# A change to a kernel

A Trainium2 kernel in Tile. Each change is traced through the code before it is run; then its result is given, and at the end why.

## The inputs

From the reference program:

~~~python
kernel_name = 'mk_adj_ffn_d2_adj_256_076f19'
~~~

The reference program's inputs, by name, type and shape:

~~~text
x: float32 [2708, 256]
adj: float32 [2708, 2708]
L0_gnn_weight: float32 [256, 256]
L0_gnn_conv_weight1: float32 [256, 1]
L0_gnn_conv_weight2: float32 [256, 1]
L0_gnn_bias: float32 [256]
L0_ffn_ln1_w: float32 [256]
L0_ffn_ln2_w: float32 [256]
L0_ffn_wq: float32 [256, 256]
L0_ffn_wk: float32 [128, 256]
L0_ffn_wv: float32 [128, 256]
L0_ffn_wo: float32 [256, 256]
L0_ffn_router_w: float32 [8, 256]
L0_ffn_w1: float32 [8, 682, 256]
L0_ffn_w2: float32 [8, 256, 682]
L0_ffn_w3: float32 [8, 682, 256]
L1_gnn_W: float32 [256, 256]
L1_gnn_b: float32 [256]
L1_gnn_S: float32 [512]
L1_ffn_router_w: float32 [8, 256]
L1_ffn_w1: float32 [8, 682, 256]
L1_ffn_w2: float32 [8, 256, 682]
L1_ffn_w3: float32 [8, 682, 256]
~~~

## The kernel

This version passes the check below. Parts that the changes do not touch are left out, as marked.

~~~python
from contextlib import ExitStack, contextmanager
import numpy as np
import concourse.bass as bass
import concourse.tile as tile
from concourse import mybir
from concourse._compat import with_exitstack
from concourse.masks import make_causal_mask, make_identity
F32 = mybir.dt.float32
AF = mybir.ActivationFunctionType
ALU = mybir.AluOpType
AX = mybir.AxisListType
I32 = mybir.dt.int32
# ... lines 13 to 15 left out
PSUM = bass.MemoryType.PSUM
P = 128
# ... lines 18 to 20 left out
NT = (N + P - 1) // P
GW = 512
GROUPS = [(c, min(GW, N - c)) for c in range(0, N, GW)]
NH, NKV, HD = 4, 2, 64
NREP = NH // NKV
HA = HD + 1
NE = 8
HID = 682
NHC = (HID + P - 1) // P
HH = HID // 2
NF = HID // P
REST = HID - NF * P
HIGH = 64
# ... lines 34 to 39 stand in the diff
LATE, LATE_T = ((7, 3), (7, 4)), 10
FLAGS = len(EARLY[0]) + len(EARLY[1]) + 1
CAP = (NT + 1) * P
HALF = NT * P // 2
ROW = 268
NS = (2 * N + NE * (P - 1)) // P
NEG = -1e30
BOUND = 400.0
SLOPE = 0.01
SBOUND = 30.0
WBOUND = 10.0
# ... lines 51 to 57 left out
class Plan:
# ... lines 59 to 66 left out
    def add(self, engine, length, run, needs=(), take=(), give=(), rank=0.0, lands=0.0):
        step = dict(engine=engine, length=length, run=run, needs=[n for n in needs if n is not None],
                    take=take, give=give, rank=rank, lands=lands, end=None)
        self.steps.append(step)
        return step
    def start(self, step, clock):
        at = clock.get(step["engine"], 0.0)
        for n in step["needs"]:
            if n["end"] is None:
# ... lines 76 to 92 left out
    def issue(self, behind=0.0):
        clock, left = {}, list(self.steps)
        while left:
            can = [(at, s) for s in left for at in [self.start(s, clock)] if at is not None]
# ... lines 97 to 106 left out
            for name in step["take"]:
                self.free[name].sort()
                self.free[name].pop(0)
            for name in step["give"]:
                self.free[name].append(step["end"] + self.HOP)
# ... lines 112 to 116 left out
def adj_ffn_kernel(ctx, tc, x, adj, vecs, bias_rows, tab, w_gnn0, w_gnn1, wqkv, wo,
                   r0, r1, w1_0, w3_0, w2_0, w1_1, w3_1, w2_1, out):
    nc = tc.nc
    const = ctx.enter_context(tc.tile_pool(name="const", bufs=1))
    resid = ctx.enter_context(tc.tile_pool(name="resid", bufs=1))
    small = ctx.enter_context(tc.tile_pool(name="small", bufs=4))
# ... lines 123 to 126 left out
    def row_tiles(name):
        with tc.tile_pool(name=name, bufs=2) as pool:
            rowp.append(pool)
            yield
            rowp.pop()
    XR = resid.tile([P, NT, ROW], F32, name="XR")
    nc.gpsimd.memset(XR[:, :, C + 1 + NE:], 0.0)
    wg, wx = [], []
    for i in range(2):
        wx.append(const.tile([P, KC, C + 2 * i], F32, name=f"wg{i}"))
        wg.append(wx[i][:, :, :C])
    vec = const.tile([P, 14], F32, name="vec")
    brow = const.tile([P, 2, C], F32, name="brow")
    rw = [const.tile([P, KC, NE], F32, name=f"rw{i}") for i in range(2)]
    nc.scalar.dma_start(out=wg[0], in_=w_gnn0.rearrange("(k p) c -> p k c", p=P))
    nc.scalar.dma_start(out=vec, in_=vecs)
    def load_rest():
        nc.scalar.dma_start(out=brow.rearrange("p a c -> p (a c)"), in_=bias_rows.to_broadcast([P, 2 * C]))
        for t, r in zip(rw, (r0, r1)):
            nc.scalar.dma_start(out=t, in_=r.rearrange("(k p) e -> p k e", p=P))
# ... lines 147 to 152 stand in the diff
    nc.gpsimd.memset(mhalf, -0.5)
    two_eps = const.tile([P, 2, 2], F32, name="two_eps")
    for i, (a, b) in enumerate(((1.0, 1e-5), (1.0 + 1e-6, 1e-11))):
        nc.gpsimd.memset(two_eps[:, 0, i:i + 1], a)
        nc.gpsimd.memset(two_eps[:, 1, i:i + 1], b)
    rev = const.tile([P, NE], F32, name="rev")
    nc.gpsimd.iota(rev, pattern=[[-1, NE]], base=NE, channel_multiplier=0,
                   allow_small_or_imprecise_dtypes=True)
    def ramp(name, shape, pattern, base=0, mult=0):
        t = const.tile(shape, F32, name=name)
        nc.gpsimd.iota(t, pattern=pattern, base=base, channel_multiplier=mult,
# ... lines 164 to 172 left out
    tail = const.tile([P, 1], F32, name="tail")
    nc.vector.tensor_scalar(tail, pidx, float(rows(NT - 1)), None, ALU.is_lt)
    allones = const.tile([P, P], F32, name="allones")
    nc.gpsimd.memset(allones, 1.0)
    before = ramp("before", [P, P], [[1, P]], 0, -1)
    nc.vector.tensor_scalar(before, before, 0.0, None, ALU.is_gt)
    hsum = const.tile([P, NT + 1, NE], F32, name="hsum")
    nc.vector.memset(hsum, 0.0)
    nc.vector.tensor_copy(hsum[0:1, 0, :], part[0:1])
    hots = const.tile([P, NT, 2, NE], F32, name="hots")
    hot = const.tile([P, NT, NE], F32, name="hot")
    below = const.tile([P, NT, NE], F32, name="below")
    expo = const.tile([P, NT, NE], F32, name="expo")
    second_best = const.tile([P, 2, NT], F32, name="second_best")
    place = const.tile([P, NT, 2], I32, name="place")
    spacer = const.tile([1, 1], F32, name="spacer")
    meansq = const.tile([P, 3, NT], F32, name="meansq")
    rw0 = const.tile([P, KC, NE], F32, name="rwn")
    none = const.tile([P, ROW], F32, name="none")
# ... lines 192 to 215 left out
    def transpose_row(dst, src, r, psum, weight=None):
        pt = psum.tile([P, KC, P], F32, tag="tr", name="pt")
        for k in range(KC):
            nc.tensor.transpose(pt[:, k, :r], src[:r, k * P:(k + 1) * P], ident[:r, :r])
        if weight is None:
# ... lines 221 to 236 left out
    wsb = const.tile([P, KC, P], F32, name="wsb")
    shift = const.tile([P, 1], F32, name="shift")
    wnorm = const.tile([P, 1], F32, name="wnorm")
    def weight_folds(add, pool, tile_, needs, rank):
        fold = small.tile([P, 2, KC], F32, name="fold", bufs=1)
        for w, col in ((wg[0], V_C1), (wg[1], V_SS)):
            v = {}
            def turn(w=w, v=v):
                v["pt"] = tile_().rearrange("p (k i c) -> p k i c", k=KC, i=KC)
                for k in range(KC):
                    for i in range(KC):
                        nc.tensor.transpose(v["pt"][:, k, i, :], w[:, i, k * P:(k + 1) * P], ident)
# ... lines 249 to 284 left out
    def route(add, tiles, ready, copied, cleared, layer, XB, xs, pool, turn_tile, turn_bank, gate_tile, gate_bank, rank):
# ... lines 286 to 325 left out
        def keep(pair):
# ... lines 327 to 408 left out
    def some_blocks(add, layer, blocks, fetched, needs, weights, xs, acc, new, named, rank):
        joins = []
        for k, (e, j, before) in enumerate(blocks):
            v = dict(xt=fetched[k])
            we = weights(e)
            names = dict(named, up=named["up"][k % len(named["up"])])
            def fetch(e=e, j=j, v=v):
                row = e * CAP + j * P
                after_all(nc.sync.dma_start(out=v["xt"], in_=xs[row:row + P, :]), xs)
# ... lines 418 to 421 left out
            def back(v=v):
                v["xT"] = new["xT"]()
                for c in range(KC):
                    to, of = v["xT"][:, c, :], v["pt"][:, c * P:(c + 1) * P]
# ... lines 426 to 429 left out
            def up(part, k=k, v=v, we=we):
                if part == 0:
                    v["up"] = new["up"](k)
                to = v["up"][part]
                if part < 2:
                    ws = [(we[part], n, P) for n in range(NF - 1)]
                else:
                    ws = [(we[0], NF - 1, P), (we[1], NF - 1, P), (we[2], 0, HIGH + REST)]
                for i, (w, n, wide) in enumerate(ws):
                    for c in range(KC):
                        nc.tensor.matmul(to[:wide, i * P:(i + 1) * P], w[:, c, n * P:n * P + wide], v["xT"][:, c, :],
                                         start=(c == 0), stop=(c == KC - 1))
# ... lines 442 to 452 left out
                nc.vector.tensor_tensor(v["hT"][:, :m, :], v["sl"][:, :m, :], b.rearrange("p (n c) -> p n c", c=P), ALU.mult)
                nc.vector.tensor_tensor(v["hT"][:, m, :], v["sl"][:, m, :], rest[:, P:2 * P], ALU.mult)
                nc.vector.tensor_tensor(v["hT"][:REST, NF, :], v["sl"][:REST, NF, :], rest[:REST, 2 * P:3 * P], ALU.mult)
# ... lines 456 to 462 left out
                nc.vector.tensor_scalar(v["ys"], v["y"][:, :C], v["xt"][:, C + 1 + e:C + 2 + e], None, ALU.mult)
# ... lines 464 to 489 left out
    def gnn(X, layer):
        v_src, v_dst = ((V_C1, V_C2), (V_SS, V_SD))[layer]
        w = wg[layer]
        with ExitStack() as s:
            s.enter_context(row_tiles(f"grow{layer}"))
            keep = s.enter_context(tc.tile_pool(name=f"gkeep{layer}", bufs=1))
# ... lines 496 to 504 left out
            with tc.tile_pool(name=f"gprep{layer}", bufs=1) as prep, \
                    tc.tile_pool(name=f"gps{layer}", bufs=2, space=PSUM) as ps:
                xnT = prep.tile([P, KC, N], F32, name="xnT")
                hT = prep.tile([P, KC, N], F32, name="hT")
# ... lines 509 to 550 left out
            with tc.tile_pool(name=f"gwork{layer}", bufs=3) as work, \
                    tc.tile_pool(name=f"gpt{layer}", bufs=4) as ptp, \
                    tc.tile_pool(name=f"gps2{layer}", bufs=3, space=PSUM) as ps, \
                    tc.tile_pool(name=f"gpo{layer}", bufs=2, space=PSUM) as pso:
# ... lines 555 to 615 left out
                nxt = softmax_row(0, ahead[0])
                for t in range(NT):
# ... lines 618 to 620 left out
                    if t + 1 < NT:
                        nxt = softmax_row(t + 1, ahead[t + 1])
# ... lines 623 to 635 left out
    def first(X, XB, norms, tops, hd, mb, xs, acc, arena, load_weights):
        W2 = NREP * P
        NQK = (NH + NKV) * HD
        with ExitStack() as s:
            ap = s.enter_context(tc.tile_pool(name="attn", bufs=1))
            af = s.enter_context(tc.tile_pool(name="af", bufs=2))
            adjp = s.enter_context(tc.tile_pool(name="adjf", bufs=3))
            ab = s.enter_context(tc.tile_pool(name="ab", bufs=2))
# ... lines 644 to 706 left out
            def project(t0):
# ... lines 708 to 727 left out
                def back():
                    v["xT"] = ab.tile([P, 2, NREP, P], F32, tag="yT", name="xTt").rearrange("p a b c -> p (a b) c")
# ... lines 730 to 768 left out
            def tile_in(t):
# ... lines 770 to 793 left out
                def fetch():
                    nc.gpsimd.indirect_dma_start(
                        out=xt, out_offset=None, in_=hd[:, :],
                        in_offset=bass.IndirectOffsetOnAxis(ap=v["ix"][:r, 0:1].bitcast(I32), axis=0),
                        compute_op=ALU.add)
# ... lines 799 to 813 left out
                    v["hT"] = af.tile([P, KC, P], F32, tag="hT", name="hTt", bufs=3)
# ... lines 815 to 838 left out
                def keep():
# ... lines 840 to 1016 left out
            early_blocks(add, 0, scored + weights, sent,
                         lambda e: weights_at(arena[:, e * WE:(e + 1) * WE]), xs[0], acc,
                         dict(mm=mm_tile, xT=lambda: af.tile([P, KC, P], F32, tag="hT", name="xTs", bufs=3),
                              up=up_banks, sl=chunks, hT=chunks,
                              ys=lambda: af.tile([P, C], F32, tag="xg", name="ys", bufs=3)),
# ... lines 1022 to 1031 left out
    def attention_any(X, XB):
        with ExitStack() as s:
            s.enter_context(row_tiles("arow"))
            ap = s.enter_context(tc.tile_pool(name="attn", bufs=1))
# ... lines 1036 to 1051 left out
            with tc.tile_pool(name="af", bufs=2) as af, \
                    tc.tile_pool(name="afp", bufs=1, space=PSUM) as afp, \
                    tc.tile_pool(name="afs", bufs=3, space=PSUM) as afs:
                tb = af.tile([P, NT, 2 * HD], F32, name="tb", bufs=1)
                nc.scalar.dma_start(out=tb, in_=tab.rearrange("p (t d) -> p t d", t=NT))
                wq_sb = af.tile([P, KC, 2 * C], F32, name="wq_sb", bufs=1)
                nc.scalar.dma_start(out=wq_sb, in_=wqkv.rearrange("(k p) d -> p k d", p=P))
                def front(t):
# ... lines 1060 to 1063 left out
                    hT = af.tile([P, KC, P], F32, tag="hT", name="hTt")
# ... lines 1065 to 1078 left out
                    for i in range(NH):
                        nc.tensor.transpose(pqT[:, i, :r], qk[:r, i, :], ident[:r, :r])
                    nc.scalar.copy(qT[:, t, :, :r], pqT[:, :, :r])
                    pkT = afp.tile([HA, NKV, P], F32, tag="pkT", name="pkT")
                    for i in range(NKV):
                        nc.tensor.transpose(pkT[:, i, :r], qk[:r, NH + i, :], ident[:r, :r])
                    nc.scalar.copy(kT[:, :, t * P:t * P + r], pkT[:, :, :r])
                def row_max(t):
# ... lines 1087 to 1090 left out
                    for i in range(NH):
                        for n, (c0, wd) in enumerate(chunks):
# ... lines 1093 to 1102 left out
                    for i in range(NH):
                        nc.tensor.transpose(pm[:, i, :r], nm[:r, i:i + 1], ident[:r, :r])
# ... lines 1105 to 1110 left out
            with tc.tile_pool(name="ab", bufs=2) as ab, \
                    tc.tile_pool(name="abe", bufs=4) as abe, \
                    tc.tile_pool(name="abs", bufs=3, space=PSUM) as abs_, \
                    tc.tile_pool(name="abo", bufs=2, space=PSUM) as abo, \
                    tc.tile_pool(name="abm", bufs=1, space=PSUM) as abm:
                W2 = NREP * P
                for t0 in range(0, NT, 2):
                    yT = ab.tile([HA, NKV, 2, NREP, P], F32, tag="yT", name="yT")
                    for g in range(NKV):
# ... lines 1120 to 1125 left out
                        for sb in range(nb):
# ... lines 1127 to 1140 left out
                            if last is not None:
# ... lines 1142 to 1158 left out
                        nc.vector.tensor_tensor(XB[:r, t, :], pw[:r], XB[:r, t, :], ALU.add)
                        nc.gpsimd.tensor_tensor(out=X[:r, t, :], in0=X[:r, t, :], in1=XB[:r, t, :], op=ALU.add)
    def second(X, XB, xs0, x1, x2, sd, mb, xs, arena, load_weights):
        groups = [range(i, min(i + GI, NT)) for i in range(0, NT, GI)]
        F = C + 1
        with ExitStack() as s:
            keep = s.enter_context(tc.tile_pool(name="skeep", bufs=1))
            work = s.enter_context(tc.tile_pool(name="swork", bufs=3))
            maskp = s.enter_context(tc.tile_pool(name="smask", bufs=1))
            pso = s.enter_context(tc.tile_pool(name="spo", bufs=GI, space=PSUM))
            psm = s.enter_context(tc.tile_pool(name="spm", bufs=2, space=PSUM))
# ... lines 1170 to 1177 stand in the diff
            assert side[0] == "mk0" and GI // 2 * NT * P <= 2 * WE
            by_tile = mks[0].rearrange("p j i -> p (j i)").rearrange("p (i j c) -> p i j c", i=GI, j=NT)
            plan = Plan(mm=2, mv=4, xn=3, xT=3, E=3, PT=3, po=GI, mk0=1, mk1=1, z=2, rT=1)
            add = plan.add
            made, normed, got = [], [], []
            def prepare(t):
                r = rows(t)
                v = {}
                rank = t / 2 - 5.0
                bank = "po" if t < 8 else "mm"
# ... lines 1188 to 1198 left out
                def turn():
                    v["pt"] = pt = (pso if bank == "po" else psm).tile([P, 4, P], F32, tag=bank, name="pt")
                    for k in range(KC):
                        nc.tensor.transpose(pt[:, k, :r], v["xn"][:r, k * P:(k + 1) * P], ident[:r, :r])
                def back():
                    v["xT"] = work.tile([P, KC, P], F32, tag="xT", name="xTs")
                    nc.scalar.copy(v["xT"][:, :, :r], v["pt"][:, :KC, :r])
                def times():
                    v["pn"] = pn = psm.tile([P, 4 * P], F32, tag="mm", name="pn")
                    for k in range(KC):
                        nc.tensor.matmul(pn[:r, :C + 2], v["xT"][:, k, :r], wx[1][:, k, :],
                                         start=(k == 0), stop=(k == KC - 1))
                    for k in range(KC):
                        nc.tensor.matmul(pn[:, 3 * P:3 * P + r], wsb[:, k, :], v["xT"][:, k, :r],
# ... lines 1213 to 1224 left out
                a = add("ACT", 0.4, back, [a], take=["xT"], give=[bank], rank=rank)
                a = add("PE", 1.3, times, [a], take=["mm"], give=["xT"], rank=rank)
                b = add("DVE", 0.3, parts, [a], rank=rank)
                made.append(add("ACT", 0.9, features, [a, b], give=["mm"], rank=rank))
# ... lines 1229 to 1232 left out
            new = dict(mm=bank, xT=lambda: work.tile([P, KC, P], F32, tag="xT", name="xTs"),
                       up=lambda k: [pso.tile([P, 4 * P], F32, tag="po", name="up") for _ in range(3)],
                       sl=chunks("E"), hT=chunks("PT"), ys=lambda: work.tile([P, C], F32, tag="xn", name="ys"))
            named = dict(mm="mm", xT="xT", up=[["po"] * 3], sl="E", hT="PT", ys="xn")
            loads, late, ends = [], [], (2, 7, LATE_T, NT - 1)
            for a, b in zip((0,) + ends, ends):
                loads.append(add("SP", 0.45 * (b - a), lambda a=a, b=b: nc.sync.dma_start(
                    out=X[:, a:b, :], in_=x1[a * P:b * P, :].rearrange("(t p) c -> p t c", p=P)),
                    late, rank=-9.0, lands=12.5 if a == 0 else 11.0 if a < LATE_T else 7.0))
                if b == LATE_T:
                    late = some_blocks(add, 0, [(*b, []) for b in LATE], [XR[:, k, :] for k in range(len(LATE))], [],
# ... lines 1244 to 1246 left out
            loads.append(add("SP", 0.5, lambda: nc.sync.dma_start(
                out=X[:rows(NT - 1), NT - 1, :], in_=x1[(NT - 1) * P:N, :]), late, rank=-9.0, lands=2.0))
            numbered = add("POOL", 0.3, lambda: nc.gpsimd.iota(
                XR[:, :, C:C + 1].bitcast(I32), pattern=[[P, NT], [0, 1]], base=0, channel_multiplier=1), late, rank=-5.0)
            for t in range(NT):
                prepare(t)
            def aggregate(g, tiles):
# ... lines 1254 to 1265 left out
                if g == 0:
                    a = add("SP", 2.8 * GI // 2, lambda: masks_by_tile(0), loads[:3], take=[side[g]], rank=-8.0, lands=2.0)
                    got.append(add("SP", 2.8 * GI // 2, lambda: masks_by_tile(1), [a] + late, rank=-8.0, lands=2.0))
                else:
                    got.append(add("SP", 2.8 * len(tiles), masks, got[-1:], take=[side[g]], rank=rank, lands=2.0))
# ... lines 1271 to 1274 left out
                def mask(j):
# ... lines 1276 to 1280 left out
                    if j in tiles:
                        a = (j - tiles[0]) * P
                        d = by_tile[:q, j, j, :] if g == 0 else v["mk"][:q, j, a:a + q]
                        nc.vector.tensor_tensor(d, d, identb[:q, :q], ALU.max)
# ... lines 1285 to 1412 left out
    def places(pool, ps, hot1, hot2):
# ... lines 1414 to 1424 left out
        while step < NT:
            nxt = pool.tile([P, NT, NE], F32, tag="run", name="run", bufs=2)
# ... lines 1427 to 1442 left out
    def slots(keep, pool, cnt):
# ... lines 1444 to 1473 left out
        tab = keep.tile([P, 2, NS], I32, name="stab")
# ... lines 1475 to 1496 left out
    def experts(layer, XB, w1, w3, w2, xs, acc):
        with ExitStack() as s:
            keep = s.enter_context(tc.tile_pool(name=f"ekeep{layer}", bufs=1))
            w1s = keep.tile([P, NE, KC, HID], F32, name="w1s")
            w3s = keep.tile([P, NE, KC, HID], F32, name="w3s")
            w2s = keep.tile([P, NE, NHC, C], F32, name="w2s")
            cut = (NHC - 1) * P
            for e in range(NE):
                nc.sync.dma_start(out=w1s[:, e], in_=w1[:, e, :].rearrange("(k p) h -> p k h", p=P))
                nc.sync.dma_start(out=w3s[:, e], in_=w3[:, e, :].rearrange("(k p) h -> p k h", p=P))
                nc.sync.dma_start(out=w2s[:, e, :NHC - 1, :],
                                  in_=w2[e, :cut, :].rearrange("(k p) c -> p k c", p=P))
                nc.sync.dma_start(out=w2s[:HID - cut, e, NHC - 1, :], in_=w2[e, cut:, :])
            with row_tiles(f"rrow{layer}"), tc.tile_pool(name=f"route{layer}", bufs=1) as rp, \
                    tc.tile_pool(name=f"fps{layer}", bufs=2, space=PSUM) as ps:
                nc.gpsimd.iota(XR[:, :, C:C + 1].bitcast(I32), pattern=[[P, NT], [0, 1]], base=0,
                               channel_multiplier=1)
                pg = ps.tile([P, NT, NE], F32, tag="pg", name="pg", bufs=1)
                for t in range(NT):
                    if layer == 0:
                        rmsnorm(XR[:, t, :C], XB[:, t, :], P)
                    xT = row_tile([P, KC, P], "xT", "xT")
                    transpose_row(xT, XR[:, t, :], P, ps, V_LN2 if layer == 0 else None)
                    for k in range(KC):
                        nc.tensor.matmul(pg[:, t, :], xT[:, k, :], rw[layer][:, k, :],
# ... lines 1522 to 1525 left out
                nc.vector.tensor_copy(XR[:, :, C + 1:C + 1 + NE], g)
                pos, cnt = places(rp, ps, hot1, hot2)
                for t in range(NT):
                    r = rows(t)
                    for p in pos:
                        scatter(xs, p[:r, t:t + 1], XR[:r, t, :])
                fill(rp, cnt, xs)
                tab, own = slots(keep, rp, cnt)
            with tc.tile_pool(name=f"slot{layer}", bufs=2) as sp, \
                    tc.tile_pool(name=f"fpu{layer}", bufs=2, space=PSUM) as pu, \
                    tc.tile_pool(name=f"fpt{layer}", bufs=1, space=PSUM) as pt_:
                def fetch(k):
                    row = nc.values_load(tab[0:1, 1, k:k + 1], engines=[SP], min_val=0,
                                         max_val=NE * CAP - P,
                                         skip_runtime_bounds_check_because="the table is clamped")
                    xt = sp.tile([P, ROW], F32, tag="xt", name="xt", bufs=4)
                    after_all(nc.sync.dma_start(out=xt, in_=xs[bass.ds(row, P), :]), xs)
                    return xt
                def front(k, xt):
                    gk = sp.tile([P, 1], F32, tag="gk", name="gk", bufs=4)
                    gj = sp.tile([P, NE], F32, tag="gj", name="gj")
                    nc.vector.scalar_tensor_tensor(gj, own[:, k, :], 1.0, xt[:, C + 1:C + 1 + NE],
                                                   ALU.mult, ALU.mult, accum_out=gk)
                    xT = sp.tile([P, KC, P], F32, tag="xT", name="xTs")
                    transpose_row(xT, xt, P, pt_, V_LN2 if layer == 0 else None)
                    return xT, gk, xt[:, C:C + 1].bitcast(I32)
                def up(h, w, xT, hid):
                    a, b = h * HH, (h + 1) * HH
                    pp = []
                    for i, wi in enumerate((w1s, w3s)):
                        p = pu.tile([P, HH], F32, tag=f"p{i}", name="pup")
                        for c in range(KC):
                            nc.tensor.matmul(p, xT[:, c, :], wi[:, bass.ds(w, 1), c, a:b],
                                             start=(c == 0), stop=(c == KC - 1))
                        pp.append(p)
                    sl = sp.tile([P, HH], F32, tag="sl", name="sl")
                    nc.scalar.activation(sl, pp[0], AF.Silu)
                    nc.vector.tensor_tensor(hid[:, a:b], sl, pp[1], ALU.mult)
                def turn(hid):
                    hT = sp.tile([P, NHC, P], F32, tag="hT", name="hT")
                    for g in range(2):
                        pt = pt_.tile([P, 3, P], F32, tag="ph", name="ph", bufs=2)
                        for i in range(3):
                            n = 3 * g + i
                            nc.tensor.transpose(pt[:hid_rows(n), i, :], hid[:, n * P:n * P + hid_rows(n)], ident)
                        if g:
                            nc.scalar.copy(hT[:, 3:5, :], pt[:, 0:2, :])
                            nc.scalar.copy(hT[:HID - cut, 5, :], pt[:HID - cut, 2, :])
# ... lines 1574 to 1576 left out
                def down(w, hT, gk, idx):
                    y = pt_.tile([P, C], F32, tag="y", name="y")
                    for n in range(NHC):
                        q = hid_rows(n)
                        nc.tensor.matmul(y, hT[:q, n, :], w2s[:q, bass.ds(w, 1), n, :],
                                         start=(n == 0), stop=(n == NHC - 1))
                    ys = sp.tile([P, C], F32, tag="ys", name="ys", bufs=3)
                    nc.vector.tensor_scalar(ys, y, gk, None, ALU.mult)
                    nc.gpsimd.indirect_dma_start(
                        out=acc[:, :], out_offset=bass.IndirectOffsetOnAxis(ap=idx, axis=0),
                        in_=ys, in_offset=None, compute_op=ALU.add)
                xt = [fetch(k) for k in range(2)]
                nxt = front(0, xt[0])
                last = None
                for k in range(NS):
                    if k + 2 < NS:
                        xt.append(fetch(k + 2))
                    w = nc.values_load(tab[0:1, 0, k:k + 1], engines=[PE], min_val=0, max_val=NE - 1,
                                       skip_runtime_bounds_check_because="the table is clamped")
                    xT, gk, idx = nxt
                    hid = sp.tile([P, HID], F32, tag="hid", name="hid")
                    up(0, w, xT, hid)
                    hT = turn(last[1]) if last is not None else None
                    up(1, w, xT, hid)
                    if k + 1 < NS:
                        nxt = front(k + 1, xt[k + 1])
                    if last is not None:
                        down(last[0], hT, *last[2:])
                    last = (w, hid, gk, idx)
                hT = turn(last[1])
                down(last[0], hT, *last[2:])
    def clear(xs, e):
        at, n = e * CAP + LEAST, MOST + HALF_B - LEAST
        nc.sync.dma_start(out=xs[at:at + n, :].rearrange("(b p) c -> p b c", p=P),
                          in_=none.unsqueeze(1).to_broadcast([P, n // P, ROW]))
    WE = 2 * KC * NF * P + KC * (HIGH + REST) + NHC * C
    def weights_at(room):
        cut = NF * P
        out, at = [], 0
        for k, n in ((KC, cut), (KC, cut), (KC, HIGH + REST), (NHC, C)):
            out.append(room[:, at:at + k * n].rearrange("p (k n) -> p k n", k=k))
            at += k * n
        return out
    def load_expert(room, w1, w3, w2, e, used=False):
        cut = NF * P
        a, b, c, d = weights_at(room)
        if not used:
            nc.gpsimd.memset(c, 0.0)
            nc.gpsimd.memset(d[:, NF, :], 0.0)
        if isinstance(e, int):
            w1v, w3v = (w[:, e, :].rearrange("(k p) h -> p k h", p=P) for w in (w1, w3))
            w2v = w2[e]
        else:
            w1v, w3v = (w[:, bass.ds(e, 1), :].rearrange("(k p) o h -> p k (o h)", p=P) for w in (w1, w3))
            w2v = w2[bass.ds(e, 1)].rearrange("o h c -> (o h) c")
        nc.sync.dma_start(out=a, in_=w1v[:, :, :cut])
        nc.sync.dma_start(out=b, in_=w3v[:, :, :cut])
# ... lines 1634 to 1658 stand in the diff
                                after_all(nc.sync.dma_start(out=xt[h * HALF_B:(h + 1) * HALF_B, :],
                                                            in_=xs[bass.ds(row, HALF_B), :]), xs)
                        else:
                            row = e * CAP + j * P
                            after_all(nc.sync.dma_start(out=xt, in_=xs[row:row + P, :]), xs)
                        xts.append(xt)
                    return xts
                def register(of, top):
                    return nc.values_load(of, engines=[SP], min_val=0, max_val=top,
                                          skip_runtime_bounds_check_because="the table is clamped")
                def front(xts):
                    B = len(xts)
                    pt = pt_.tile([P, KC, 2, P], F32, tag="tr", name="pt")
                    xT = sp.tile([P, KC, 2, P], F32, tag="xT", name="xTs", bufs=3)
                    for b, xt in enumerate(xts):
                        for c in range(KC):
                            nc.tensor.transpose(pt[:, c, b, :], xt[:, c * P:(c + 1) * P], ident)
                    if layer == 1:
                        nc.scalar.copy(xT[:, :, :B, :], pt[:, :, :B, :])
                    else:
                        for c in range(KC):
# ... lines 1680 to 1688 stand in the diff
                        else:
                            parts = [(w[2], HIGH + REST)]
                        for i, (wn, to) in enumerate(parts):
                            for c in range(KC):
                                nc.tensor.matmul(pp[:to, i, :B, :], wn[:, c, :], xT[:, c, :B, :],
                                                 start=(c == 0), stop=(c == KC - 1))
                        sl = sp.tile([P, 2, P], F32, tag="sl", name="sl", bufs=3)
                        if n < NF:
                            nc.scalar.activation(sl[:, :B, :], pp[:, 0, :B, :], AF.Silu)
# ... lines 1698 to 1716 stand in the diff
                        add_rows(acc, yw, xt[:, C:C + 1], layer)
                halves = [slice(h * HALF_B, (h + 1) * HALF_B) for h in range(2)]
                def up_halves(w, xT, xt, pair):
                    big, gate, both = (pu.tile([P, 2 * C], F32, tag="pp", name="pup") for _ in range(3))
                    cut = (NF - 1) * P
                    for to, at, i, a, b in ((big, 0, 0, 0, cut), (both, 0, 0, cut, cut + P), (both, P, 1, cut, cut + P),
                                            (both, 2 * P, 2, 0, HIGH + REST), (gate, 0, 1, 0, cut)):
                        for c in range(KC):
                            for q, wh in zip(halves, w):
                                nc.tensor.matmul(to[q, at:at + b - a], xT[:, c, 0, q], wh[i][:, c, a:b],
                                                 start=(c == 0), stop=(c == KC - 1))
                    hid = sp.tile([P, NHC * P], F32, tag="hid", name="hid")
                    m, end = 2 * P, NF * P
                    nc.scalar.activation(hid[:, :cut], big, AF.Silu)
                    nc.scalar.activation(hid[:, cut:end], both[:, :P], AF.Silu)
                    nc.scalar.activation(hid[:, end:HID], both[:, m + HIGH:m + HIGH + REST], AF.Silu)
                    nc.vector.tensor_tensor(hid[:, cut:end], hid[:, cut:end], both[:, P:m], ALU.mult)
                    nc.vector.tensor_tensor(hid[:, end:HID], hid[:, end:HID], both[:, m:m + REST], ALU.mult)
                    nc.vector.tensor_tensor(hid[:, :cut], hid[:, :cut], gate, ALU.mult)
                    gj = sp.tile([P, NE], F32, tag="gj", name="gj")
                    gk = sp.tile([P, 1], F32, tag="gk", name="gk")
                    nc.vector.scalar_tensor_tensor(gj, own[:, pair, :], 1.0, xt[:, C + 1:C + 1 + NE],
                                                   ALU.mult, ALU.mult, accum_out=gk)
                    return hid, gk
                def turn_halves(k, hid):
                    hT = hTs[k % len(hTs)]
                    for n0, n1 in ((0, 4), (4, NHC)):
                        pt = pu.tile([P, 4, P], F32, tag="pp", name="pth")
                        for n in range(n0, n1):
                            q = hid_rows(n)
                            nc.tensor.transpose(pt[:q, n - n0, :], hid[:, n * P:n * P + q], ident)
                        if n1 < NHC:
                            nc.scalar.copy(hT[:, n0:n1, 0, :], pt)
                        else:
                            nc.vector.tensor_copy(hT[:, n0:NF, 0, :], pt[:, :NF - n0, :])
                            nc.vector.tensor_copy(hT[:REST, NF, 0, :], pt[:REST, NF - n0, :])
                    return hT
                def down_halves(w, hT, xt, gk):
                    y = bank()
                    for n in range(NHC):
                        for q, wh in zip(halves, w):
                            nc.tensor.matmul(y[q, :], hT[:, n, 0, q], wh[3][:, n, :], start=(n == 0), stop=(n == NHC - 1))
                    yw = sp.tile([P, C], F32, tag="ys", name="ys", bufs=4)
                    nc.vector.tensor_scalar(yw, y, gk, None, ALU.mult)
                    upper = sp.tile([P, 1], F32, tag="upper", name="upper")
# ... lines 1762 to 1764 left out
                def table():
                    tt, red = nc.vector.tensor_tensor, nc.vector.tensor_reduce
                    few = MORE
                    full = keep.tile([P, NE, few], F32, name="mfull")
                    nc.vector.tensor_scalar(full, counts[:, layer, :].unsqueeze(2).to_broadcast([P, NE, few]),
                                            float(-NB * P), 1.0 / HALF_B, ALU.add, ALU.mult)
                    tt(full, full, sidx[:, :few].unsqueeze(1).to_broadcast([P, NE, few]), ALU.is_gt)
                    nb = keep.tile([P, NE], F32, name="mnb")
                    red(nb, full, AX.X, ALU.add)
                    lower = keep.tile([P, NE, NE], F32, name="mlower")
                    tt(lower, nb.unsqueeze(1).to_broadcast([P, NE, NE]), upto, ALU.mult)
                    incl = keep.tile([P, NE], F32, name="mincl")
                    red(incl, lower, AX.X, ALU.add)
                    nc.vector.tensor_copy(halves_used[:, layer:layer + 1], incl[:, NE - 1:])
                    past = keep.tile([P, few, NE - 1], F32, name="mpast")
                    tt(past, incl[:, :NE - 1].unsqueeze(1).to_broadcast([P, few, NE - 1]),
                       sidx[:, :few].unsqueeze(2).to_broadcast([P, few, NE - 1]), ALU.is_le)
                    ex, j = (keep.tile([P, few], F32, name=f"mx{i}") for i in range(2))
                    red(ex, past, AX.X, ALU.add)
                    tt(past, past, nb[:, :NE - 1].unsqueeze(1).to_broadcast([P, few, NE - 1]), ALU.mult)
                    red(j, past, AX.X, ALU.add)
                    tt(j, sidx[:, :few], j, ALU.subtract)
                    nc.vector.tensor_scalar(j, j, float(HALF_B), float(NB * P), ALU.mult, ALU.add)
                    nc.vector.scalar_tensor_tensor(j, ex, float(CAP), j, ALU.mult, ALU.add)
                    nc.vector.tensor_scalar(j, j, float((NE - 1) * CAP + MOST), None, ALU.min)
                    for h, q in enumerate(halves):
                        tt(own[q], ex[q, h::2].unsqueeze(2).to_broadcast([HALF_B, few // 2, NE]),
                           eidx[q].unsqueeze(1).to_broadcast([HALF_B, few // 2, NE]), ALU.is_equal)
                    nc.vector.tensor_copy(tab[:, 0, :], ex)
                    nc.vector.tensor_copy(tab[:, 1, :], j)
                own = keep.tile([P, MORE // 2, NE], F32, name="mown")
                tab = keep.tile([P, 2, MORE], I32, name="mtab")
                pc = bank()
                nc.tensor.matmul(pc[:, :NE], allones, hsum[:, NT, :], start=True, stop=True)
                nc.vector.tensor_tensor(counts[:, layer, :], pc[:, :NE], part, ALU.subtract)
                done = [b[:2] for b in EARLY[layer]] + list(() if layer else LATE)
                units = []
                for e in range(NE):
                    left = [(e, j) for j in range(NB) if (e, j) not in done]
# ... lines 1804 to 1826 stand in the diff
                        if layer == 0:
                            tests.append((LATE[0][0], LATE_T, LATE[0][1] * P, ALU.is_gt))
                        for i, (e_, t, places, test) in enumerate(tests):
                            nc.tensor.matmul(pc[:, i:i + 1], allones, hsum[:, t, e_:e_ + 1], start=True, stop=True)
                            to = i + layer * (FLAGS - len(EARLY[1]))
                            nc.vector.tensor_scalar(missed[:, to:to + 1], pc[:, i:i + 1], float(e_ * CAP + places), None, test)
                    if layer == 1 and unit[0] == (3, 0):
                        raise_flag(keep, lambda name: bank())
# ... lines 1835 to 1848 stand in the diff
                        f(*args)
                for f, *args in downs[len(units)]:
                    f(*args)
    dram = ctx.enter_context(tc.tile_pool(name="dram", bufs=1, space=bass.MemoryType.DRAM))
    def network_any():
        xs = [dram.tile([NE * CAP, ROW], F32, name=f"xsa{i}") for i in range(2)]
        acc = [dram.tile([N + P, C], F32, name=f"acca{i}") for i in range(2)]
        XB = XR[:, :, :C]
        for layer in range(2):
            with tc.tile_pool(name=f"xa{layer}", bufs=1) as xp:
                X = new_x(xp, layer)
                load_x(X, acc[0] if layer else x)
                if layer == 0:
                    nc.gpsimd.memset(XR[:, NT - 1, :], 0.0)
# ... lines 1863 to 1872 left out
    def network(norms, tops, hd, mb, sd):
        xs = [dram.tile([NE * CAP, ROW], F32, name=f"xs{i}") for i in range(2)]
        acc = [dram.tile([N + P, C], F32, name="acc0")]
        XB = XR[:, :, :C]
        ws = (w1_0, w3_0, w2_0), (w1_1, w3_1, w2_1)
        nc.gpsimd.memset(XR[:, NT - 1, :], 0.0)
        nc.gpsimd.iota(XR[:, :, C:C + 1].bitcast(I32), pattern=[[P, NT], [0, 1]], base=0, channel_multiplier=1)
        with tc.tile_pool(name="arena", bufs=1) as ar:
            arena = ar.tile([P, 2 * WE], F32, name="arena")
            def load_weights(layer):
                return lambda e: load_expert(arena[:, e * WE:(e + 1) * WE], *ws[layer], e)
            with tc.tile_pool(name="x0", bufs=1) as xp:
                first(new_x(xp, 0), XB, norms, tops, hd, mb, xs, acc[0], arena, load_weights(0))
            experts_blocks(0, *ws[0], xs[0], acc[0], arena)
            with tc.tile_pool(name="x1", bufs=1) as xp:
# ... lines 1888 to 1905 left out
    def raise_flag(fp, bank):
# ... lines 1907 to 1915 left out
        nc.vector.tensor_scalar(bad[:, 3, 1:3], halves_used, float(MORE), None, ALU.is_gt)
# ... lines 1917 to 1936 left out
    again = nc.values_load(flag[0:1, 0:1], min_val=0, max_val=8 * P * NT,
                           skip_runtime_bounds_check_because="a count of 8 * P * NT flags")
    with tc.If(again > 0):
        network_any()
def _rope_table():
# ... lines 1942 to 1944 left out
    tab = np.concatenate([c, c, -s, s], axis=1).astype(np.float32)
    return np.ascontiguousarray(tab.reshape(NT, P, 2 * HD).transpose(1, 0, 2).reshape(P, -1))
def kernel(**inputs):
# ... lines 1948 to 1953 left out
    arrays = {
# ... lines 1955 to 1960 left out
        "tab": _rope_table(),
# ... lines 1962 to 1968 left out
    for i in range(2):
        for n in ("w1", "w3"):
# ... lines 1971 to 1981 left out
~~~

## The check

Each version is built for the chip and then run in the instruction-level simulator with its race detector on. The run must end, and the outputs must be finite and agree with the reference within bounds. A version can fail by a data race, a semaphore race, a deadlock, NaN or inf, wrong values, a read of memory that it has not written, or a refusal by the build. The simulator fills memory that was never written with NaN and refuses most reads of bytes that still belong to an earlier tile. Tile gives a tile its slot at its first write; tiles of one tag take their slots in the order in which the code first writes them, while other ready work may be reordered; a deadlock over slots is found when the kernel is built.

## Change 1, to the kernel above

~~~diff
--- before.py
+++ after.py
@@ -34,6 +34,7 @@
 GI = 6
 NB = 5
 HALF_B = 64
+AHEAD = 5
 MORE = 10
 LEAST, MOST = 512, 960
 EARLY = ((0, 0, 12), (0, 1, 12), (0, 2, 18)), ((0, 0, 12), (0, 1, 12), (0, 2, 18), (1, 0, 12))
@@ -147,6 +148,8 @@
         nc.scalar.dma_start(out=wg[1], in_=w_gnn1.rearrange("(k p) c -> p k c", p=P))
     ident = const.tile([P, P], F32, name="ident")
     make_identity(nc, ident)
+    identb = const.tile([P, P], BF16, name="identb")
+    nc.vector.tensor_copy(identb, ident)
     offdiag = const.tile([P, P], F32, name="offdiag")
     nc.vector.tensor_scalar(offdiag, ident, -1.0, 1.0, ALU.mult, ALU.add)
     mhalf = const.tile([P, GI], F32, name="mhalf")
@@ -1170,8 +1173,6 @@
             hb = keep.tile([P, NT, F], F32, name="hb")
             sb = keep.tile([P, N], F32, name="sb")
             dcol = keep.tile([P, NT], F32, name="dcol")
-            identb = keep.tile([P, P], BF16, name="identb")
-            nc.vector.tensor_copy(identb, ident)
             mks = [arena[:, :NT * GI * P // 2].bitcast(BF16).rearrange("p (j i) -> p j i", j=NT),
                    maskp.tile([P, NT, GI * P], BF16, name="mk")]
             side = [f"mk{(len(groups) - 1 - g + 1) % 2}" for g in range(len(groups))]
@@ -1634,25 +1635,26 @@
         nc.sync.dma_start(out=c[:, :, :REST], in_=w3v[:, :, cut:])
         nc.sync.dma_start(out=c[:, :, HIGH:], in_=w1v[:, :, cut:])
         nc.sync.dma_start(out=d[:, :NF, :], in_=w2v[:cut, :].rearrange("(k p) c -> p k c", p=P))
-        for q in (0, HIGH):
-            nc.sync.dma_start(out=d[q:q + REST, NF, :], in_=w2v[cut:, :])
+        nc.sync.dma_start(out=d[:REST, NF, :], in_=w2v[cut:, :])
     def experts_blocks(layer, w1, w3, w2, xs, acc, arena):
         with ExitStack() as s:
+            sp = s.enter_context(tc.tile_pool(name=f"slot{layer}", bufs=2))
+            hTs = [sp.tile([P, NHC, 2, P], F32, name=f"hT{i}", bufs=1) for i in range(3)]
+            for hT in hTs:
+                nc.vector.memset(hT[:, NF, :, :], 0.0)
             keep = s.enter_context(tc.tile_pool(name=f"bkeep{layer}", bufs=1))
-            hTs = [keep.tile([P, NHC, 2, P], F32, name=f"hT{i}") for i in range(3)]
-            for hT in hTs:
-                nc.gpsimd.memset(hT[:, NF, :, :], 0.0)
             rooms = [arena[:, :WE], arena[:, WE:], keep.tile([P, WE], F32, name="room")]
             more_rooms = [keep.tile([P, WE], F32, name=f"more{i}") for i in range(2)]
-            with tc.tile_pool(name=f"slot{layer}", bufs=2) as sp, \
-                    tc.tile_pool(name=f"bpu{layer}", bufs=5, space=PSUM) as pu, \
+            ring = [XR[:, t, :] for t in range(AHEAD, NT)]
+            with tc.tile_pool(name=f"bpu{layer}", bufs=5, space=PSUM) as pu, \
                     tc.tile_pool(name=f"bpt{layer}", bufs=1, space=PSUM) as pt_:
                 def bank():
                     return pt_.tile([P, 2 * C], F32, tag="y", name="y", bufs=2)[:, :C]
                 def fetch(unit):
                     xts = []
                     for e, j in unit:
-                        xt = sp.tile([P, ROW], F32, tag="xt", name="xt", bufs=9)
+                        xt = ring.pop(0)
+                        ring.append(xt)
                         if e is None:
                             for h in range(2):
                                 row = register(tab[0:1, 1, j + h:j + h + 1], NE * CAP - HALF_B)
@@ -1680,9 +1682,11 @@
                             nc.scalar.activation(xT[:, c, :B, :], pt[:, c, :B, :], AF.Copy,
                                                  scale=vec[:, V_LN2 + c:V_LN2 + c + 1])
                     return xT
-                def up(k, w, xT, B):
+                def up(k, w, xT, B, between):
                     hT = hTs[k % len(hTs)]
                     for n in range(NHC):
+                        if n == NHC // 2:
+                            between()
                         pp = pu.tile([P, 2, 2, P], F32, tag="pp", name="pup")
                         if n < NF:
                             parts = [(w[i][:, :, n * P:(n + 1) * P], P) for i in range(2)]
@@ -1698,19 +1702,13 @@
                             nc.vector.tensor_tensor(hT[:, n, :B, :], sl[:, :B, :], pp[:, 1, :B, :], ALU.mult)
                         else:
                             nc.scalar.activation(sl[:REST, :B, :], pp[HIGH:HIGH + REST, 0, :B, :], AF.Silu)
-                            for b in range(B):
-                                q = HIGH * b
-                                nc.vector.tensor_tensor(hT[q:q + REST, n, b, :], sl[:REST, b, :],
-                                                        pp[:REST, 0, b, :], ALU.mult)
+                            nc.vector.tensor_tensor(hT[:REST, n, :B, :], sl[:REST, :B, :], pp[:REST, 0, :B, :], ALU.mult)
                     return hT
                 def down(e, w, hT, xts):
                     ys = [bank() for _ in xts]
                     for b, y in enumerate(ys):
-                        for n in range(NF):
-                            nc.tensor.matmul(y, hT[:, n, b, :], w[3][:, n, :], start=(n == 0), stop=False)
-                    for b, y in enumerate(ys):
-                        part_ = slice(HIGH * b, HIGH * (b + 1)) if len(ys) > 1 else slice(0, P)
-                        nc.tensor.matmul(y, hT[part_, NF, b, :], w[3][part_, NF, :], start=False, stop=True)
+                        for n in range(NHC):
+                            nc.tensor.matmul(y, hT[:, n, b, :], w[3][:, n, :], start=(n == 0), stop=(n == NHC - 1))
                     for y, xt in zip(ys, xts):
                         yw = sp.tile([P, C], F32, tag="ys", name="ys", bufs=4)
                         nc.vector.tensor_scalar(yw, y, xt[:, C + 1 + e:C + 2 + e], None, ALU.mult)
@@ -1804,23 +1802,25 @@
                     if 2 <= e < 2 + MORE // 2:
                         units.append([(None, 2 * (e - 2))])
                     units += [left[i:i + 2] for i in range(0, len(left), 2)]
-                xt = [fetch(u) for u in units[:2]]
+                xt = [fetch(u) for u in units[:3]]
                 nxt = [front(x) for x in xt[:2]]
                 asked, more_asked = 1, 0
-                turns, downs = {}, {}
+                waiting, downs = [], {}
                 for k, unit in enumerate(units):
                     e = unit[0][0]
+                    if more_asked < MORE and (k == 1 or k > 1 and units[k - 2][0][0] is None):
+                        if k == 1:
+                            table()
+                        for room in more_rooms:
+                            load_expert(room, w1, w3, w2, register(tab[0:1, 0, more_asked:more_asked + 1], NE - 1), more_asked > 1)
+                            more_asked += 1
                     if k == 0 or e is not None and e + 2 < NE and asked < e + 2 and units[k - 1][0][0] == e:
                         asked += 1
                         load_expert(rooms[asked % 3], w1, w3, w2, asked, asked > 2)
-                    if k == 1:
-                        table()
-                    if k == 2 or k > 2 and units[k - 3][0][0] is None and more_asked < MORE:
-                        for room in more_rooms:
-                            load_expert(room, w1, w3, w2, register(tab[0:1, 0, more_asked:more_asked + 1], NE - 1), more_asked > 1)
-                            more_asked += 1
-                    if k + 2 < len(units):
-                        xt.append(fetch(units[k + 2]))
+                    if k == 0:
+                        xt += [fetch(u) for u in units[3:AHEAD]]
+                    if k + AHEAD < len(units):
+                        xt.append(fetch(units[k + AHEAD]))
                     if unit[0] == (2, 2):
                         pc = bank()
                         tests = [(e, t, (j + 1) * P, ALU.is_lt) for e, j, t in EARLY[layer]]
@@ -1835,14 +1835,15 @@
                     if e is None:
                         we = [weights_at(room) for room in more_rooms]
                         hid, gk = up_halves(we, nxt[k], xt[k][0], unit[0][1] // 2)
-                        turns[k + 1] = (k, hid, we, xt[k][0], gk)
+                        waiting.append((k, hid, we, xt[k][0], gk))
                     else:
+                        def between():
+                            while waiting:
+                                of, hid, wm, x, gk = waiting.pop()
+                                downs.setdefault(k, []).append((down_halves, wm, turn_halves(of, hid), x, gk))
                         we = weights_at(rooms[e % 3])
-                        hT = up(k, we, nxt[k], len(unit))
+                        hT = up(k, we, nxt[k], len(unit), between)
                         downs.setdefault(k + 1, []).append((down, e, we, hT, xt[k]))
-                    if k in turns:
-                        of, hid, we, x, gk = turns[k]
-                        downs.setdefault(k + 1, []).append((down_halves, we, turn_halves(of, hid), x, gk))
                     if k + 2 < len(units):
                         nxt.append(front(xt[k + 2]))
                     for f, *args in downs.get(k, ()):
~~~

### Trace

**1. The diff, in order.**
- `AHEAD = 5` is a new constant.
- `identb` moves from `keep` in `second` to `const`, and is written there by `nc.vector.tensor_copy`.
- `load_expert` writes w2's last 42 rows once, at `d[:REST, NF, :]`, with no second copy at partition 64.
- `experts_blocks` enters pool `sp` first. `hTs` moves from `keep` to `sp` with `bufs=1`, zeroed by VectorE.
- `fetch` takes its destination from `ring`, the list `XR[:, t, :]` for t = 5..NT-1, instead of tag `xt` with 9 slots.
- `up` takes a callback `between`, run at n == 3. The last chunk is written by one `tensor_tensor` on `[:REST, n, :B, :]`.
- `down` runs six full-height matmuls per bank.
- The loop moves `table()` and the `more_rooms` loads. It starts with three fetches, adds `units[3:AHEAD]` at k == 0, then fetches `k + AHEAD`.
- `turns` becomes `waiting`, drained by `between`.

**2. `identb`.** It is written right after `make_identity(nc, ident)` and read only in `second`. The name resolves from the enclosing function, and the copy is fp32 to bf16 within SBUF. Its 256 bytes per partition only change pool. Nothing is wrong here.

**3. Last chunk of the hidden rows.** REST = 682 - 640 = 42. Does the full-height matmul with `hT[:, NF, b, :]` meet stale rows? `nc.vector.memset(hT[:, NF, :, :], 0.0)` zeroes all 128 partitions. Later writes in `up` and `turn_halves` touch `[:REST]` only. On the weight side, a first use of a room runs `nc.gpsimd.memset(d[:, NF, :], 0.0)`, and later loads touch `:REST`. Rows 42..127 are therefore 0 times 0. The new `tensor_tensor` has one PSUM input (`pp[:REST, 0, :B, :]`) and one SBUF input, both starting at partition 0, so it is legal for VectorE.

**4. PSUM.** `pp` has 5 slots of 2 KiB, `tr` 1 and `y` 2, which makes 8 banks, unchanged. In `down`, each y has its own bank and one start/stop group. `down_halves` keeps its two groups on partitions 0-63 and 64-127, which are different quadrants. The Trainium skill's PSUM page gives zero regions as bank × quadrant, so those two groups do not clear each other's bits.

**5. The units, by hand, layer 0.** `done` holds (0,0), (0,1), (0,2), (7,3), (7,4), and NB = 5.
- e = 0: left is (0,3), (0,4), giving unit 0.
- e = 1: five left, giving units 1, 2, 3 of sizes 2, 2, 1.
- e = 2: `units.append([(None, 2 * (e - 2))])` makes unit 4 = [(None, 0)]. Units 5, 6, 7 follow.
- e = 3..6: four units each (8..23), the first of each being a None unit.
- e = 7: units 24 and 25.

In layer 1, `done` is (0,0), (0,1), (0,2), (1,0). Then e = 0 gives unit 0, e = 1 gives units 1 and 2, and the first None unit is unit 3.

**6. Is the ring long enough?** `side[0] == "mk0"` needs an even number of groups. With `GI // 2 * NT * P <= 2 * WE` and WE = 2560 + 212 + 1536 = 4308, NT is at most 22. GI = 6 together with row index 18 in `hsum` points to four groups, so NT is 19..22 and the ring has 14..17 entries. When unit k+5 is fetched, units k-1..k+5 are live. The largest sum of seven neighbours is 2+2+2+1+1+2+2 = 12 in layer 0 and 2+2+2+1+2+2+1 = 12 in layer 1. Either fits in 14, so no live row tile is overwritten in program order.

**7. `between` and `waiting`.** Take the None unit m = 4. Iteration 4 appends to `waiting`. Iteration 5 calls `up`, whose `between` writes `hTs[4 % 3]` while `up` writes `hTs[5 % 3]`, so the buffers differ. The entry goes to `downs[5]`, which runs at the end of iteration 5. The next `more_rooms` load comes at k = 6, since `units[4][0][0] is None`, after the last read of those rooms in program order. Loads at k = 1, 6, 10, 14, 18 take `more_asked` to 10, matching five None units. In the last None group (unit 20), iteration 21 drains it, so nothing is left over.

**8. Who writes `tab` before its first read?** The fetch of a None unit runs `row = register(tab[0:1, 1, j + h:j + h + 1], NE * CAP - HALF_B)`, a `values_load` from SBUF. The only writers of this `tab` are the last lines of `table()`: `nc.vector.tensor_copy(tab[:, 0, :], ex)` and `nc.vector.tensor_copy(tab[:, 1, :], j)`.

The old order in layer 0 was `table()` at k == 1 and unit 4 fetched at k = 2. In layer 1, unit 3 was fetched at k = 1, after that trip's `table()`. Both were sound.

New order in layer 0:
- Before the loop, `fetch(u) for u in units[:3]` takes units 0, 1, 2, none of them None.
- At k = 0 the first condition needs k == 1 or k > 1, so `table()` does not run. `load_expert` loads expert 2.
- Still at k = 0, `xt += [fetch(u) for u in units[3:AHEAD]]` fetches units 3 and 4. Unit 4 is [(None, 0)], so `register` reads `tab[0:1, 1, 0:1]` and `tab[0:1, 1, 1:2]`.
- At k = 1 `table()` runs and writes `tab` for the first time.

**9. Can anything close that?** Could an earlier write exist between the allocation and the loop? The printed lines from `tab = keep.tile([P, 2, MORE], I32, name="mtab")` to the loop, among them the count matmul, the subtraction, `done`, the unit list and the first calls of `fetch` and `front`, do not write `tab`. Could scheduling move `table()` ahead? Dependencies follow the order in which the code issues accesses. A read issued first has no producer, and the later write is ordered behind it as a write after a read. The tile gets its slot only at its first write, so the read has no contents of its own to reach. `skip_runtime_bounds_check_because="the table is clamped"` rests on the clamp inside `table()`, which has not run. Layer 1 has the same defect: its unit 3 is fetched at k = 0.

**10. Remaining places.** In layer 0 the ring leaves the tail partitions of `XR[:, NT - 1, :]` holding fetched rows. How `second` treats them lies in omitted lines, and they would be finite. The matmul and scratch changes raise no further question.

**11. Weighing.** Ring capacity, zero padding, hT rotation and room reuse all hold. The certain fault on every schedule is the layer 0 fetch of unit 4 at k = 0, which reads `tab` before any write. The likeliest report is a read of never-written memory. A build-time refusal of a tile read before its first write is the main alternative label. Wrong values would need the read to be let through.

Verdict before the run: it reads memory that it has not written, or goes out of bounds (chance of passing: 3 in 100).

### Result

The version read memory that it had not written, or went out of bounds.

~~~text
RuntimeError: Attempt to read data for sbuf tensor mtab_4009 (id: 697) accessed memory that's potentially conflicting with
  - qk_2947 (line 835, id: 573)
~~~

## Trying a fix

Steps 8 and 9 found this fault. The message's `mtab_4009` (id 697) is their `tab`; its unwritten bytes still overlap `qk_2947`, to which line 835 and id 573 belong. `table()` must precede `units[3:AHEAD]` at k == 0, which covers both layers and keeps the deeper prefetch.

~~~diff
--- before.py
+++ after.py
@@ -1810,6 +1810,4 @@
                     e = unit[0][0]
                     if more_asked < MORE and (k == 1 or k > 1 and units[k - 2][0][0] is None):
-                        if k == 1:
-                            table()
                         for room in more_rooms:
                             load_expert(room, w1, w3, w2, register(tab[0:1, 0, more_asked:more_asked + 1], NE - 1), more_asked > 1)
@@ -1819,4 +1817,5 @@
                         load_expert(rooms[asked % 3], w1, w3, w2, asked, asked > 2)
                     if k == 0:
+                        table()
                         xt += [fetch(u) for u in units[3:AHEAD]]
                     if k + AHEAD < len(units):
~~~

Both rows of `tab` are now written before the first None fetch, in layer 0 and in layer 1, and before the expert loads at k == 1. The inputs of `table()` exist before the loop, and no tile is added. The remaining risk is a fault that the stopped run hid, in the reuse of `XR` rows or in omitted readers of their tails. The printed counts hold, so a pass is likely. Chance of passing: 80 in 100.

The patched version passed the check.

The pass confirms that `table()` before the k == 0 fetches is enough in both layers; the patched version was not run on a chip. The patch cures the fault and keeps the deeper prefetch. It gives up the place of `table()` behind unit 0: its VectorE work now comes before `up` of that unit in code order. Calling it just after the three first fetches would serve too.

## Why change 1 failed

An address table has to be written before any fetch whose row is loaded from it. The rule that decides the case is the check's: the simulator refuses most reads of bytes that still belong to an earlier tile, and it refused this one. Before the change, the first None fetch came at k = 2 in layer 0 and at k = 1 in layer 1, each after `table()`, and that order alone protected `register`. That the reported read was layer 0's is likely; the message names no layer or instruction.

A chip would be harmed too (not run): old bits would become the row of an `xs` DMA with the runtime bounds check skipped, and `table()` clamps only later. The DMA would bring wrong rows or address outside `xs`. The Trainium skill's page on debugging hangs gives invalid addresses as a cause of aborts.

The trace in hindsight. Step 8 decided it, and step 9 closed the ways out: no printed line writes `tab` before the k = 0 fetch. Both hold.

Recounted: WE = 2560 + 212 + 1536 = 4308; 384 · NT <= 8616 gives NT at most 22; None units are 4, 8, 12, 16, 20 in layer 0; extra loads fall at k = 1, 6, 10, 14, 18; the largest window of seven units sums to 12 in both layers.

Step 6 infers NT, KC and C, since the lines of N, C and KC are left out, and step 10 rests on omitted lines of `second`.

The result settles step 11's doubt between a build refusal and a simulator read error. The patched version keeps the ring, the zero padding and the hT rotation, and its pass shows no second fault behind the first.

To carry over. When a prefetch is deepened or partly moved ahead of a loop, list which units it now reaches and check that any table their addresses are loaded from is written before that earlier fetch, in each layer's unit order.
